# A change to a kernel

A Trainium2 kernel in raw Bass. Each change is traced through the code before it is run; then its result is given, and at the end why.

## The inputs

From the reference program:

~~~python
kernel_name = 'mk_adj_preln_d1_adj_r2_9f0a53'
_drawn_inputs = setup_inputs
def setup_inputs(seed: int=0):
    np.random.seed(seed)
    _w = jnp.asarray
    def _rec_inputs():
        import jax
        import jax.numpy as jnp
        _gk = jax.random.key(seed)
        x = -0.0002928 + 1 * jax.random.normal(jax.random.fold_in(_gk, 1), (64, 128, 128), jnp.float32)
        _w = (1.0 + jnp.arange(128, dtype=jnp.float32)) ** (-0.5)
        _w = _w / _w.mean()
        _pij = jnp.clip(0.03125 * _w[:, None] * _w[None, :], 0.0, 1.0)
        _a = jax.random.uniform(jax.random.fold_in(_gk, 2), (64, 128, 128)) < _pij
        adj = _a.astype(jnp.int32)
        return (x, adj)
    x, adj = _rec_inputs()
    def _L0_gnn_setup():
        import jax, jax.numpy as jnp
        import numpy as np
        OUT = 128
        NUM_LAYERS = 3
        def _gru_cell(inp, h, w_ih, w_hh, b_ih, b_hh):
            gi = inp @ w_ih.T + b_ih
            gh = h @ w_hh.T + b_hh
            i_r, i_z, i_n = jnp.split(gi, 3, axis=-1)
            h_r, h_z, h_n = jnp.split(gh, 3, axis=-1)
            r = jax.nn.sigmoid(i_r + h_r)
            z = jax.nn.sigmoid(i_z + h_z)
            n = jnp.tanh(i_n + r * h_n)
            return (1.0 - z) * n + z * h
        key = jax.random.key(seed)
        ks = jax.random.split(key, 8)
        B, N, D = (32, 256, 128)
        x = jax.random.normal(ks[0], (B, N, D), dtype=jnp.float32)
        adj = jax.random.randint(ks[1], (B, N, N), 0, 2, dtype=jnp.int32)
        s = 1.0 / np.sqrt(OUT)
        weight = jax.random.uniform(ks[2], (NUM_LAYERS, OUT, OUT), jnp.float32, -s, s)
        w_ih = jax.random.uniform(ks[3], (3 * OUT, OUT), jnp.float32, -s, s)
        w_hh = jax.random.uniform(ks[4], (3 * OUT, OUT), jnp.float32, -s, s)
        b_ih = jax.random.uniform(ks[5], (3 * OUT,), jnp.float32, -s, s)
        b_hh = jax.random.uniform(ks[6], (3 * OUT,), jnp.float32, -s, s)
        return {'x': x, 'adj': adj, 'weight': weight, 'w_ih': w_ih, 'w_hh': w_hh, 'b_ih': b_ih, 'b_hh': b_hh}
    _L0_gnn_all = _L0_gnn_setup()
    _L0_gnn_in = {k: v for k, v in _L0_gnn_all.items() if k in ('weight', 'w_ih', 'w_hh', 'b_ih', 'b_hh')}
    del _L0_gnn_all
    return {'x': x, 'adj': adj, 'L0_gnn_weight': _L0_gnn_in['weight'], 'L0_gnn_w_ih': _L0_gnn_in['w_ih'], 'L0_gnn_w_hh': _L0_gnn_in['w_hh'], 'L0_gnn_b_ih': _L0_gnn_in['b_ih'], 'L0_gnn_b_hh': _L0_gnn_in['b_hh']}
def setup_inputs(seed=0):
    import zlib
    import numpy as np
    out = dict(_drawn_inputs(seed))
    spreads = {}
    factors = {}
    for name, (base, spread) in spreads.items():
        noise = np.random.default_rng([zlib.crc32(name.encode()), seed]).standard_normal(out[name].shape)
        drawn = base * np.exp(spread * noise) if base else spread * noise
        out[name] = jnp.asarray(drawn.astype(out[name].dtype))
    for name, factor in factors.items():
        out[name] = (out[name] * factor).astype(out[name].dtype)
    return out
~~~

## The kernel

This version passes the check below. Lines that stand in the diff are not repeated here, as marked.

~~~python
from contextlib import ExitStack
import concourse.bass as bass
from concourse import mybir
F32 = mybir.dt.float32
F16 = mybir.dt.float16
I32 = mybir.dt.int32
ALU = mybir.AluOpType
ACT = mybir.ActivationFunctionType
AX_X = mybir.AxisListType.X
P = 128
GPG = 4
N = GPG * P
LAYERS = 3
R, Z, NN = range(3)
GATES = 3
WHH = LAYERS
SLOTS_W = LAYERS + 1
EPS = 1e-5
H_SCALE = 2.0 ** 11
# ... lines 20 to 78 stand in the diff
        def psum(name):
            return ctx.enter_context(nc.psum_tensor(name, [P, N], F32))
        def sem(name):
            return ctx.enter_context(nc.semaphore(name))
        ps_r, ps_z, ps_hn = psum("ps_r"), psum("ps_z"), psum("ps_hn")
        ps_in = [psum("ps_in0"), psum("ps_in1")]
        ps_u, ps_turn, ps_turn0 = psum("ps_u"), psum("ps_turn"), psum("ps_turn0")
        def halves(bank):
            return bank[:, :].bitcast(F16).rearrange("p (c n) -> p c n", c=2)
        x_all = sb("x_all", [P, graphs * P], F32)
        adj_int = sb("adj_int", [P, graphs * P], I32)
        adj_one = sb("adj_one", [P, graphs * P], F16)
        ident = sb("ident", [P, P], F32)
        ident16 = sb("ident16", [P, P], F16)
        ident_out = sb("ident_out", [P, P], F16)
        wih_rows = sb("wih_rows", [P, GATES, P], F32)
        wl_rows = sb("wl_rows", [P, LAYERS, P], F32)
        wih_t = sb("wih_t", [P, GATES, P], F32)
        wl_t = sb("wl_t", [P, LAYERS, P], F32)
        w_rows = sb("w_rows", [P, GATES, SLOTS_W, P], F32)
        w_hi = sb("w_hi", [P, GATES, SLOTS_W, P], F16)
        w_lo = sb("w_lo", [P, GATES, SLOTS_W, P], F16)
        bias_rows = sb("bias_rows", [2 * GATES, P], F32)
        biases = sb("biases", [P, 2 * GATES], F32)
        bias_ih, bias_hh = biases[:, 0:GATES], biases[:, GATES:2 * GATES]
        w_top = sb("w_top", [P, GATES], F32)
        w_scale = sb("w_scale", [P, GATES], F32)
        back_scale = sb("back_scale", [P, GATES], F32)
        gate_bias = sb("gate_bias", [P, GATES], F32)
# ... lines 108 to 121 stand in the diff
        rn_sb = sb("rn_sb", [P, N], F32)
# ... lines 123 to 128 stand in the diff
        s_rows, s_const, s_wturn, s_whi, s_wlo = (
            sem("s_rows"), sem("s_const"), sem("s_wturn"), sem("s_whi"), sem("s_wlo"))
        s_bn, s_mom, s_var, s_inv, s_normed, s_one = (
            sem("s_bn"), sem("s_mom"), sem("s_var"), sem("s_inv"), sem("s_normed"), sem("s_one"))
        s_hi0, s_nodes0, s_turn0, s_state16_0, s_state0 = (
            sem("s_hi0"), sem("s_nodes0"), sem("s_turn0"), sem("s_state16_0"), sem("s_state0"))
        s_agg, s_uhi, s_ulo = sem("s_agg"), sem("s_uhi"), sem("s_ulo")
        s_pr, s_pn, s_pz = sem("s_pr"), sem("s_pn"), sem("s_pz")
        s_r, s_z, s_rn, s_nsum, s_tanh = sem("s_r"), sem("s_z"), sem("s_rn"), sem("s_nsum"), sem("s_tanh")
        s_diff, s_step, s_state, s_hi, s_lo = (
            sem("s_diff"), sem("s_step"), sem("s_state"), sem("s_hi"), sem("s_lo"))
        s_turn = sem("s_turn")
        s_taken = [None] + [sem(f"s_taken{l}") for l in range(1, LAYERS + 1)]
        block = ctx.enter_context(nc.Block())
        def wait_before(eng, s, value):
# ... lines 144 to 156 stand in the diff
        def _(sp):
# ... lines 158 to 186 stand in the diff
                wh, wl = w_hi[:, gate, slot, :], w_lo[:, gate, slot, :]
                pe.matmul(bank[:, :], wh, hi, start=first, stop=False)
# ... lines 189 to 206 stand in the diff
                        m = pe.transpose(bank[:, s * P:(s + 1) * P], w_rows[:, g, s, :], ident[:, :])
                    m.then_inc(s_wturn, 1)
# ... lines 209 to 233 stand in the diff
                product(ps_z, Z, WHH, hi, lo, True, False)
            def input_part(it):
                hi, lo, s = u16[:, 0, :], u16[:, 1, :], it.layer - 1
# ... lines 237 to 287 stand in the diff
                    act.wait_ge(s_prod, g + 1)
                    act.activation(w_rows[:, g, 0:LAYERS, :].rearrange("p l d -> p (l d)"), bank[:, 0:LAYERS * P],
                                   ACT.Copy, scale=1.0 / U_SCALE).then_inc(s_rows, 1)
                for g, bank in enumerate((ps_r, ps_z, ps_u)):
                    act.wait_ge(s_wturn, g + 1)
                    act.activation(w_hi[:, g, :, :].rearrange("p s e -> p (s e)"), bank[:, :],
                                   ACT.Copy).then_inc(s_whi, 1)
                act.wait_ge(s_const, 3)
# ... lines 296 to 302 stand in the diff
                wait_before(act, s_rn, it.n)
                act.activation(r_sb[:, :], ps_r[:, :], ACT.Sigmoid,
# ... lines 305 to 311 stand in the diff
                act.wait_ge(s_agg, it.n + 1)
# ... lines 313 to 360 stand in the diff
                dve.memset(half_neg[:, :], -0.5).then_inc(s_ident16, 1)
# ... lines 362 to 371 stand in the diff
                                      AX_X, ALU.max, apply_absolute_value=True).then_inc(s_scale, 1)
                dve.wait_ge(s_scale, GATES)
                dve.tensor_scalar(w_top[:, :], w_top[:, :], 2.0 ** -60, 2.0 ** 60, ALU.max, ALU.min).then_inc(s_scale, 1)
                dve.wait_ge(s_scale, GATES + 1)
                top_bits = w_top[:, :].bitcast(I32)
                dve.tensor_scalar(top_bits, top_bits, EXPONENT_BITS, None, ALU.bitwise_and).then_inc(s_scale, 1)
                dve.wait_ge(s_scale, GATES + 2)
                dve.reciprocal(w_scale[:, :], w_top[:, :]).then_inc(s_scale, 1)
                dve.tensor_scalar(back_scale[:, :], w_top[:, :], 1.0 / (W_TOP * H_SCALE), None, ALU.mult).then_inc(s_scale, 1)
                dve.wait_ge(s_scale, GATES + 4)
# ... lines 382 to 391 stand in the diff
                dve.tensor_scalar(bhn_scaled[:, :], bias_hh[:, NN:NN + 1], w_scale[:, NN:NN + 1], W_TOP * H_SCALE,
                                  ALU.mult, ALU.mult).then_inc(s_const, 1)
# ... lines 394 to 424 stand in the diff
                dve.scalar_tensor_tensor(out=u16[:, 1, :], in0=ps_u[:, :], scalar=U_SCALE, in1=u16[:, 0, :],
                                         op0=ALU.mult, op1=ALU.subtract).then_inc(s_ulo, 1)
            def n_sum(it):
                dve.wait_ge(s_r, it.n + 1)
                dve.scalar_tensor_tensor(out=rn_sb[:, :], in0=ps_hn[:, :], scalar=bhn_scaled[:, :], in1=r_sb[:, :],
# ... lines 430 to 493 stand in the diff
                pool.memset(ident[:, :], 0.0).then_inc(s_zero, 1)
# ... lines 495 to 533 stand in the diff
    from concourse.bass_utils import run_bass_kernel_spmd
    nc = bacc.Bacc("TRN2", target_bir_lowering=False, num_devices=1)
    names = ["x", "adj", "L0_gnn_weight", "L0_gnn_w_ih", "L0_gnn_w_hh", "L0_gnn_b_ih", "L0_gnn_b_hh"]
    arrays, args = {}, []
    for name in names:
        a = np.ascontiguousarray(inputs[name])
        arrays[f"in_{name}"] = a
        args.append(nc.dram_tensor(f"in_{name}", a.shape, mybir.dt.from_np(a.dtype), kind="ExternalInput").ap())
    shape = inputs["x"].shape
    args.append(nc.dram_tensor("out_h", shape, F32, kind="ExternalOutput").ap())
    build(nc, *args)
    done = run_bass_kernel_spmd(nc, [arrays], core_ids=[0])
    return done.results[0]["out_h"]
~~~

## The check

Each version is built for the chip and then run in the instruction-level simulator with its race detector on. The run must end, and the outputs must be finite and agree with the reference within bounds. A version can fail by a data race, a semaphore race, a deadlock, NaN or inf, wrong values, a read of memory that it has not written, or a refusal by the build. The simulator fills memory that was never written with NaN and refuses most reads of bytes that still belong to an earlier tile.

## Change 1, to the kernel above

~~~diff
--- before.py
+++ after.py
@@ -20,59 +20,32 @@
 U_SCALE = 2.0 ** -6
 W_TOP = 2.0 ** 13
 EXPONENT_BITS = 0x7F800000
-POS = 2 * LAYERS
+BATCH = 4
+ITEMS = LAYERS * BATCH
+LAG = 3
+STATS_AT = {3: 0, 5: 1, 8: 2, 11: 3}
+NORM_AT = {4: 0, 6: 1, 9: 2, 12: 3}
+SPLIT_AT = {5: 0, 7: 1, 10: 2, 13: 3}
+TURN0_AT = {6: 0, 8: 1, 11: 2, 14: 3}
 class Item:
-    def __init__(self, n, k, layer, ab):
-        self.n, self.layer, self.ab = n, layer, ab
-        self.pair = k - layer
-        self.group = 2 * self.pair + ab
+    def __init__(self, q, m):
+        self.n = q * ITEMS + m
+        self.layer = m % ITEMS // BATCH + 1
+        self.j = m % BATCH
+        self.group = (q + m // ITEMS) * BATCH + self.j
+        self.parity = m % 2
 class Step:
-    def __init__(self, pos, item, back, early, early_before):
-        self.pos, self.item, self.back = pos, item, back
-        self.early, self.early_before = early, early_before
-def slot_items(t, pairs):
-    return [(l, ab) for l in (3, 2, 1) for ab in (0, 1) if 0 <= t - l < pairs]
-def slot_steps(t, k, pairs):
-    first = sum(len(slot_items(s, pairs)) for s in range(t))
-    base = first if isinstance(k, int) else k * POS - (t * POS - first)
-    order = [(s, l, ab) for s in range(max(t - 3, 0), t + 1) for l, ab in slot_items(s, pairs)]
-    here = len(order) - len(slot_items(t, pairs))
-    n_of = {item: i - here for i, item in enumerate(order)}
-    def item(i):
-        if not 0 <= i < len(order):
-            return None
-        s, l, ab = order[i]
-        return Item(base + (i - here), k + (s - t), l, ab)
-    def early(i):
-        if not 0 <= i < len(order):
-            return False
-        s, l, ab = order[i]
-        return l > 1 and n_of.get((s - 1, l - 1, ab), -99) == i - here - 2
-    steps = []
-    for pos in range(POS):
-        l, ab = 3 - pos // 2, pos % 2
-        i = order.index((t, l, ab)) if (t, l, ab) in order else None
-        if i is None:
-            steps.append(Step(pos, None, [None] * 4, False, False))
-        else:
-            steps.append(Step(pos, item(i), [item(i - j) for j in range(4)], early(i), early(i - 1)))
-    return steps
-def drain_steps(t, pairs):
-    order = [(t, l, ab) for l, ab in slot_items(t, pairs)]
-    total = sum(len(slot_items(s, pairs)) for s in range(t + 1))
-    last = [Item(total - len(order) + i, t, l, ab) for i, (_, l, ab) in enumerate(order)]
-    for j in range(1, 4):
-        back = [None] * 4
-        for b in range(j, 4):
-            if 0 <= len(last) - 1 + j - b < len(last):
-                back[b] = last[len(last) - 1 + j - b]
-        yield Step(None, None, back, True, True)
+    def __init__(self, q, m, first=0, last=None):
+        def item(i):
+            return Item(q, i) if i >= first and (last is None or i <= last) else None
+        self.m = m
+        self.item = item(m)
+        self.back = [item(m - i) for i in range(LAG + 1)]
+        self.turned_before = item(m - LAG - 1)
 def build(nc, x, adj, weight, w_ih, w_hh, b_ih, b_hh, out):
     graphs = x.shape[0]
     groups = graphs // GPG
-    pairs = groups // 2
-    steady = range(LAYERS, pairs)
-    last_slot = pairs + LAYERS - 1
+    batches = groups // BATCH
     with ExitStack() as ctx:
         def sb(name, shape, dt):
             return ctx.enter_context(nc.sbuf_tensor(name, shape, dt))
@@ -108,14 +81,14 @@
         neg_scale = sb("neg_scale", [P, 1], F32)
         bhn_scaled = sb("bhn_scaled", [P, 1], F32)
         half_neg = sb("half_neg", [P, GPG], F32)
-        stats = sb("stats", [P, 2, GPG, 6], F32)
-        moments = sb("moments", [P, 2, GPG, 2], F32)
-        var_eps = sb("var_eps", [P, 2, GPG], F32)
-        inv_std = sb("inv_std", [P, 2, GPG], F32)
-        normed = sb("normed", [P, 2, N], F32)
-        state = sb("state", [P, LAYERS + 1, 2, N], F32)
-        state16 = sb("state16", [P, LAYERS + 1, 2, 2, N], F16)
-        nodes16 = sb("nodes16", [P, LAYERS, 2, 2, N], F16)
+        stats = sb("stats", [P, BATCH, GPG, 6], F32)
+        moments = sb("moments", [P, BATCH, GPG, 2], F32)
+        var_eps = sb("var_eps", [P, BATCH, GPG], F32)
+        inv_std = sb("inv_std", [P, BATCH, GPG], F32)
+        normed = sb("normed", [P, BATCH, N], F32)
+        state = sb("state", [P, 2, BATCH, N], F32)
+        state16 = sb("state16", [P, 2, BATCH, 2, N], F16)
+        nodes16 = sb("nodes16", [P, 2, BATCH, 2, N], F16)
         u16 = sb("u16", [P, 2, N], F16)
         r_sb = sb("r_sb", [P, N], F32)
         z_sb = sb("z_sb", [P, 2, N], F32)
@@ -123,6 +96,8 @@
         diff = sb("diff", [P, 2, N], F32)
         step_sb = sb("step_sb", [P, N], F32)
         s_w, s_x, s_adj, s_store = sem("s_w"), sem("s_x"), sem("s_adj"), sem("s_store")
+        s_x_first = [sem(f"s_x_first{j}") for j in range(BATCH)]
+        s_adj_first = [sem(f"s_adj_first{j}") for j in range(BATCH)]
         s_zero, s_ident, s_ident16, s_scale, s_bias = (
             sem("s_zero"), sem("s_ident"), sem("s_ident16"), sem("s_scale"), sem("s_bias"))
         s_wt, s_wt_sb, s_prod = sem("s_wt"), sem("s_wt_sb"), sem("s_prod")
@@ -144,13 +119,14 @@
             if isinstance(value, int) and value <= 0:
                 return
             eng.wait_ge(s, value)
-        def slots(eng, slot):
-            for t in range(steady.start):
-                slot(t, t)
-            with eng.Fori(steady.start, steady.stop) as k:
-                slot(steady.start, k)
-            for t in range(steady.stop, last_slot + 1):
-                slot(t, t)
+        def run(eng, step):
+            for m in range(LAG):
+                step(Step(0, m), 0, False)
+            with eng.Fori(0, batches - 1) as q:
+                for m in range(LAG, ITEMS + LAG):
+                    step(Step(q, m), q, True)
+            for m in range(LAG, ITEMS + LAG):
+                step(Step(batches - 1, m, last=ITEMS - 1), batches - 1, False)
         def group_columns(group):
             return bass.ds(group * N, N)
         @block.sync
@@ -158,29 +134,35 @@
             x_src = x.rearrange("g n d -> n g d")
             adj_src = adj.rearrange("g s t -> s g t")
             out_dst = out.rearrange("g n d -> n g d")
-            pair_graphs = 2 * GPG
-            def load(k):
-                first = k * pair_graphs if isinstance(k, int) else sp.snap(k * pair_graphs)
-                cols = bass.ds(first * P, 2 * N)
-                src = bass.ds(first, pair_graphs)
-                wait_before(sp, s_x, k * 16)
-                wait_before(sp, s_adj, k * 16)
-                sp.dma_start(x_all[:, cols].rearrange("p (g d) -> p g d", d=P), x_src[:, src, :]).then_inc(s_x, 16)
-                if isinstance(k, int):
+            batch_graphs = BATCH * GPG
+            for j in range(BATCH):
+                cols, src = slice(j * N, (j + 1) * N), slice(j * GPG, (j + 1) * GPG)
+                sp.dma_start(x_all[:, cols].rearrange("p (g d) -> p g d", d=P), x_src[:, src, :]).then_inc(s_x_first[j], 16)
+                if j == 0:
                     sp.dma_start(wih_rows[:, :, :], w_ih.rearrange("(g e) f -> e g f", e=P)).then_inc(s_w, 16)
                     sp.dma_start(wl_rows[:, :, :], weight.rearrange("l d f -> d l f")).then_inc(s_w, 16)
-                    sp.dma_start(w_rows[:, :, WHH, :], w_hh.rearrange("(g e) f -> e g f", e=P)).then_inc(s_w, 16)
                     sp.dma_start(bias_rows[0:GATES, :], b_ih.rearrange("(g e) -> g e", e=P)).then_inc(s_w, 16)
                     sp.dma_start(bias_rows[GATES:2 * GATES, :], b_hh.rearrange("(g e) -> g e", e=P)).then_inc(s_w, 16)
+                    sp.dma_start(w_rows[:, :, WHH, :], w_hh.rearrange("(g e) f -> e g f", e=P)).then_inc(s_w, 16)
+                sp.dma_start(adj_int[:, cols].rearrange("p (g d) -> p g d", d=P), adj_src[:, src, :]).then_inc(s_adj_first[j], 16)
+            def load(q):
+                first = q * batch_graphs if isinstance(q, int) else sp.snap(q * batch_graphs)
+                cols, src = bass.ds(first * P, BATCH * N), bass.ds(first, batch_graphs)
+                if not isinstance(q, int):
+                    sp.wait_ge(s_x, (q - 1) * 16)
+                    sp.wait_ge(s_adj, (q - 1) * 16)
+                sp.dma_start(x_all[:, cols].rearrange("p (g d) -> p g d", d=P), x_src[:, src, :]).then_inc(s_x, 16)
                 sp.dma_start(adj_int[:, cols].rearrange("p (g d) -> p g d", d=P), adj_src[:, src, :]).then_inc(s_adj, 16)
-            load(0)
-            with sp.Fori(1, pairs) as k:
-                load(k)
+            load(1)
+            with sp.Fori(2, batches) as q:
+                load(q)
             with sp.Fori(0, groups) as g:
                 sp.wait_ge(s_taken[LAYERS], g + 1)
                 sp.dma_start(out_dst[:, bass.ds(g * GPG, GPG), :],
                              x_all[:, group_columns(g)].rearrange("p (g d) -> p g d", d=P)).then_inc(s_store, 16)
             sp.wait_ge(s_store, groups * 16)
+        def source(it):
+            return 0 if it.layer == 1 else 1
         @block.tensor
         def _(pe):
             def product(bank, gate, slot, hi, lo, first, last):
@@ -189,18 +171,20 @@
                 pe.matmul(bank[:, :], wh, lo, start=False, stop=False)
                 return pe.matmul(bank[:, :], wl, hi, start=False, stop=last)
             def setup():
+                pe.wait_ge(s_ident, 1)
                 pe.wait_ge(s_w, 5 * 16)
-                pe.wait_ge(s_ident, 1)
+                for l in range(LAYERS):
+                    pe.transpose(ps_z[:, l * P:(l + 1) * P], wl_rows[:, l, :], ident[:, :])
+                m = pe.transpose(ps_u[:, 0:2 * GATES], bias_rows[:, :], ident[0:2 * GATES, 0:2 * GATES])
+                m.then_inc(s_wt, 1)
                 for g in range(GATES):
-                    pe.transpose(ps_r[:, g * P:(g + 1) * P], wih_rows[:, g, :], ident[:, :])
-                for l in range(LAYERS):
-                    m = pe.transpose(ps_z[:, l * P:(l + 1) * P], wl_rows[:, l, :], ident[:, :])
-                m = pe.transpose(ps_u[:, 0:2 * GATES], bias_rows[:, :], ident[0:2 * GATES, 0:2 * GATES])
+                    m = pe.transpose(ps_r[:, g * P:(g + 1) * P], wih_rows[:, g, :], ident[:, :])
                 m.then_inc(s_wt, 1)
                 pe.wait_ge(s_wt_sb, 2)
                 for g, bank in enumerate((ps_hn, ps_in[0], ps_in[1])):
                     pe.matmul(bank[:, 0:LAYERS * P], wih_t[:, g, :], wl_t[:, :, :].rearrange("p l d -> p (l d)"),
                               start=True, stop=True).then_inc(s_prod, 1)
+                pe.wait_ge(s_bias, 1)
                 for g, bank in enumerate((ps_r, ps_z, ps_u)):
                     pe.wait_ge(s_rows, GATES + 1 + g)
                     for s in range(SLOTS_W):
@@ -209,25 +193,26 @@
                 pe.wait_ge(s_wlo, GATES)
                 pe.wait_ge(s_ident16, 3)
             def aggregate(it):
-                l, ab = it.layer, it.ab
-                if l == 1:
+                if it.layer == 1:
                     pe.wait_ge(s_nodes0, it.group + 1)
                     pe.wait_ge(s_one, it.group + 1)
                 else:
-                    pe.wait_ge(s_taken[l - 1], it.group + 1)
+                    pe.wait_ge(s_taken[it.layer - 1], it.group + 1)
                 wait_before(pe, s_ulo, it.n)
                 for b in range(GPG):
                     cols = slice(b * P, (b + 1) * P)
                     a = adj_one[:, bass.ds(it.group * N + b * P, P)]
-                    pe.matmul(ps_u[:, cols], nodes16[:, l - 1, ab, 0, cols], a, start=True, stop=False)
-                    m = pe.matmul(ps_u[:, cols], nodes16[:, l - 1, ab, 1, cols], a, start=False, stop=True)
+                    pe.matmul(ps_u[:, cols], nodes16[:, source(it), it.j, 0, cols], a, start=True, stop=False)
+                    m = pe.matmul(ps_u[:, cols], nodes16[:, source(it), it.j, 1, cols], a, start=False, stop=True)
                 m.then_inc(s_agg, 1)
-            def hidden_part(it):
-                hi, lo = (state16[:, it.layer - 1, it.ab, c, :] for c in (0, 1))
+            def hidden_part_r(it):
+                hi, lo = (state16[:, source(it), it.j, c, :] for c in (0, 1))
                 if it.layer == 1:
                     pe.wait_ge(s_state16_0, it.group + 1)
                 wait_before(pe, s_r, it.n)
                 product(ps_r, R, WHH, hi, lo, True, False)
+            def hidden_part(it):
+                hi, lo = (state16[:, source(it), it.j, c, :] for c in (0, 1))
                 wait_before(pe, s_rn, it.n)
                 product(ps_hn, NN, WHH, hi, lo, True, True)
                 wait_before(pe, s_z, it.n)
@@ -237,51 +222,56 @@
                 pe.wait_ge(s_ulo, it.n + 1)
                 product(ps_r, R, s, hi, lo, False, True).then_inc(s_pr, 1)
                 wait_before(pe, s_diff, it.n - 1)
-                product(ps_in[parity(it)], NN, s, hi, lo, True, True).then_inc(s_pn, 1)
+                product(ps_in[it.parity], NN, s, hi, lo, True, True).then_inc(s_pn, 1)
                 product(ps_z, Z, s, hi, lo, False, True).then_inc(s_pz, 1)
-            def turn(it, before):
-                l, ab = it.layer, it.ab
+            def turn(it, st):
                 pe.wait_ge(s_lo, it.n + 1)
+                before = st.turned_before
                 if before is not None:
                     pe.wait_ge(s_taken[before.layer], before.group + 1)
+                else:
+                    pe.wait_ge(s_rn, st.item.n)
                 for b in range(GPG):
                     cols = slice(b * P, (b + 1) * P)
                     for c in (0, 1):
-                        part = state16[:, l, ab, c, cols]
-                        if l < LAYERS:
+                        part = state16[:, 1, it.j, c, cols]
+                        if it.layer < LAYERS:
                             m = pe.transpose(halves(ps_turn)[:, c, cols], part, ident16[:, :])
                         else:
                             m = pe.matmul(ps_turn[:, cols], part, ident_out[:, :], start=(c == 0), stop=(c == 1))
                 m.then_inc(s_turn, 1)
-            def turn_normed(group, ab):
+            def turn_normed(group, j):
                 pe.wait_ge(s_nodes0, group + 1)
                 wait_before(pe, s_state16_0, group)
                 for b in range(GPG):
                     cols = slice(b * P, (b + 1) * P)
                     for c in (0, 1):
-                        m = pe.transpose(halves(ps_turn0)[:, c, cols], nodes16[:, 0, ab, c, cols], ident16[:, :])
+                        m = pe.transpose(halves(ps_turn0)[:, c, cols], nodes16[:, 0, j, c, cols], ident16[:, :])
                 m.then_inc(s_turn0, 1)
-            def slot(t, k):
-                for st in slot_steps(t, k, pairs):
-                    if st.item is not None:
-                        if st.early and st.back[2] is not None:
-                            turn(st.back[2], st.back[3])
-                        aggregate(st.item)
-                        hidden_part(st.item)
-                        input_part(st.item)
-                        if not st.early and st.back[2] is not None:
-                            turn(st.back[2], st.back[3])
-                    if st.pos in (1, 2) and 0 <= t - 1 < pairs:
-                        turn_normed(2 * (k - 1) + st.pos - 1, st.pos - 1)
+            def step(st, q, prepare):
+                it, b3 = st.item, st.back[3]
+                if it is not None:
+                    aggregate(it)
+                    hidden_part_r(it)
+                if b3 is not None:
+                    turn(b3, st)
+                if it is not None:
+                    hidden_part(it)
+                if prepare and st.m in TURN0_AT:
+                    turn_normed((q + 1) * BATCH + TURN0_AT[st.m], TURN0_AT[st.m])
+                elif isinstance(q, int) and q == 0 and st.m < LAG:
+                    turn_normed(st.m + 1, st.m + 1)
+                if it is not None:
+                    input_part(it)
             setup()
-            slots(pe, slot)
-            for st in drain_steps(last_slot, pairs):
-                if st.back[2] is not None:
-                    turn(st.back[2], st.back[3])
+            turn_normed(0, 0)
+            run(pe, step)
         @block.scalar
         def _(act):
             def setup():
-                act.wait_ge(s_wt, 1)
+                act.wait_ge(s_zero, 1)
+                act.activation(r_sb[:, 0:1], ident[:, 0:1], ACT.Sigmoid)
+                act.wait_ge(s_wt, 2)
                 act.activation(wih_t[:, :, :].rearrange("p g e -> p (g e)"), ps_r[:, 0:GATES * P],
                                ACT.Copy).then_inc(s_wt_sb, 1)
                 for g, bank in enumerate((ps_hn, ps_in[0], ps_in[1])):
@@ -296,7 +286,7 @@
             def gate_z(it):
                 act.wait_ge(s_pz, it.n + 1)
                 wait_before(act, s_step, it.n - 1)
-                act.activation(z_sb[:, parity(it), :], ps_z[:, :], ACT.Sigmoid,
+                act.activation(z_sb[:, it.parity, :], ps_z[:, :], ACT.Sigmoid,
                                bias=gate_bias[:, Z:Z + 1], scale=neg_scale[:, :]).then_inc(s_z, 1)
             def gate_r(it):
                 act.wait_ge(s_pr, it.n + 1)
@@ -305,7 +295,7 @@
                                bias=gate_bias[:, R:R + 1], scale=back_scale[:, R:R + 1]).then_inc(s_r, 1)
             def gate_n(it):
                 act.wait_ge(s_nsum, it.n + 1)
-                bank = ps_in[parity(it)]
+                bank = ps_in[it.parity]
                 act.activation(bank[:, :], bank[:, :], ACT.Tanh,
                                bias=biases[:, NN:NN + 1], scale=back_scale[:, NN:NN + 1]).then_inc(s_tanh, 1)
             def u_hi(it):
@@ -313,48 +303,45 @@
                 act.activation(u16[:, 0, :], ps_u[:, :], ACT.Copy, scale=U_SCALE).then_inc(s_uhi, 1)
             def state_hi(it):
                 act.wait_ge(s_state, it.n + 1)
-                act.activation(state16[:, it.layer, it.ab, 0, :], state[:, it.layer, it.ab, :],
-                               ACT.Copy).then_inc(s_hi, 1)
+                act.activation(state16[:, 1, it.j, 0, :], state[:, 1, it.j, :], ACT.Copy).then_inc(s_hi, 1)
             def take_turned(it):
                 act.wait_ge(s_turn, it.n + 1)
-                act.activation(nodes16[:, it.layer, it.ab, :, :].rearrange("p c n -> p (c n)"),
+                act.activation(nodes16[:, 1, it.j, :, :].rearrange("p c n -> p (c n)"),
                                ps_turn[:, :].bitcast(F16), ACT.Copy).then_inc(s_taken[it.layer], 1)
-            def take_normed(group, ab):
+            def take_normed(group, j):
                 act.wait_ge(s_turn0, group + 1)
-                act.activation(state16[:, 0, ab, :, :].rearrange("p c n -> p (c n)"),
+                act.activation(state16[:, 0, j, :, :].rearrange("p c n -> p (c n)"),
                                ps_turn0[:, :].bitcast(F16), ACT.Copy).then_inc(s_state16_0, 1)
-            def slot(t, k):
-                for st in slot_steps(t, k, pairs):
-                    if st.item is not None:
-                        _, b1, b2, b3 = st.back
-                        if b1 is not None:
-                            gate_z(b1)
-                        if st.early:
-                            if b3 is not None and not st.early_before and b3.layer < LAYERS:
-                                take_turned(b3)
-                            state_hi(b2)
-                            if b2.layer < LAYERS:
-                                take_turned(b2)
-                        u_hi(st.item)
-                        if b1 is not None:
-                            gate_n(b1)
-                        if not st.early:
-                            if b2 is not None:
-                                state_hi(b2)
-                            if b3 is not None and not st.early_before and b3.layer < LAYERS:
-                                take_turned(b3)
-                        gate_r(st.item)
-                    if st.pos in (2, 3) and 0 <= t - 1 < pairs:
-                        take_normed(2 * (k - 1) + st.pos - 2, st.pos - 2)
-            setup()
-            slots(act, slot)
-            for st in drain_steps(last_slot, pairs):
-                _, b1, b2, b3 = st.back
+            def normed_hi(group, j):
+                act.wait_ge(s_normed, (group + 1) * GPG)
+                act.activation(nodes16[:, 0, j, 0, :], normed[:, j, :], ACT.Relu).then_inc(s_hi0, 1)
+            def step(st, q, prepare):
+                it, b1, b2, b3 = st.back
                 if b1 is not None:
                     gate_z(b1)
+                if it is not None:
+                    u_hi(it)
+                if b1 is not None:
                     gate_n(b1)
                 if b2 is not None:
                     state_hi(b2)
+                if b3 is not None and b3.layer < LAYERS:
+                    take_turned(b3)
+                if prepare and st.m in SPLIT_AT:
+                    normed_hi((q + 1) * BATCH + SPLIT_AT[st.m], SPLIT_AT[st.m])
+                if it is not None:
+                    gate_r(it)
+                if prepare and st.m in TURN0_AT:
+                    take_normed((q + 1) * BATCH + TURN0_AT[st.m], TURN0_AT[st.m])
+                elif isinstance(q, int) and q == 0 and st.m < LAG:
+                    take_normed(st.m + 1, st.m + 1)
+                    if st.m + 2 < BATCH:
+                        normed_hi(st.m + 2, st.m + 2)
+            setup()
+            normed_hi(0, 0)
+            take_normed(0, 0)
+            normed_hi(1, 1)
+            run(act, step)
         @block.vector
         def _(dve):
             def setup():
@@ -362,10 +349,11 @@
                 dve.wait_ge(s_ident, 1)
                 dve.tensor_copy(ident16[:, :], ident[:, :]).then_inc(s_ident16, 1)
                 dve.tensor_scalar(ident_out[:, :], ident[:, :], 1.0 / H_SCALE, None, ALU.mult).then_inc(s_ident16, 1)
-            def setup_weights():
+            def turn_weights():
                 dve.wait_ge(s_wt, 1)
                 dve.tensor_copy(wl_t[:, :, :].rearrange("p l d -> p (l d)"), ps_z[:, 0:LAYERS * P]).then_inc(s_wt_sb, 1)
                 dve.tensor_copy(biases[:, :], ps_u[:, 0:2 * GATES]).then_inc(s_bias, 1)
+            def scale_weights():
                 for g in range(GATES):
                     dve.wait_ge(s_rows, g + 1)
                     dve.tensor_reduce(w_top[:, g:g + 1], w_rows[:, g, :, :].rearrange("p s d -> p (s d)"),
@@ -382,10 +370,6 @@
                 for g in range(GATES):
                     rows = w_rows[:, g, :, :].rearrange("p s d -> p (s d)")
                     dve.tensor_scalar(rows, rows, w_scale[:, g:g + 1], W_TOP, ALU.mult, ALU.mult).then_inc(s_rows, 1)
-                for g, bank in enumerate((ps_r, ps_z, ps_u)):
-                    dve.wait_ge(s_whi, g + 1)
-                    dve.tensor_tensor(w_lo[:, g, :, :].rearrange("p s e -> p (s e)"), bank[:, :],
-                                      w_hi[:, g, :, :].rearrange("p s e -> p (s e)"), ALU.subtract).then_inc(s_wlo, 1)
                 dve.wait_ge(s_bias, 1)
                 dve.tensor_tensor(gate_bias[:, :], bias_ih, bias_hh, ALU.add).then_inc(s_bias, 1)
                 dve.tensor_scalar(neg_scale[:, :], back_scale[:, Z:Z + 1], -1.0, None, ALU.mult).then_inc(s_const, 1)
@@ -394,31 +378,34 @@
                 dve.wait_ge(s_bias, 2)
                 dve.tensor_scalar(gate_bias[:, Z:Z + 1], gate_bias[:, Z:Z + 1], -1.0, None, ALU.mult).then_inc(s_const, 1)
                 dve.wait_ge(s_const, 3)
+            def split_weights():
+                for g, bank in enumerate((ps_r, ps_z, ps_u)):
+                    dve.wait_ge(s_whi, g + 1)
+                    dve.tensor_tensor(w_lo[:, g, :, :].rearrange("p s e -> p (s e)"), bank[:, :],
+                                      w_hi[:, g, :, :].rearrange("p s e -> p (s e)"), ALU.subtract).then_inc(s_wlo, 1)
             def adjacency(group):
                 dve.tensor_scalar(adj_one[:, group_columns(group)], adj_int[:, group_columns(group)], 0.0, None,
                                   ALU.not_equal).then_inc(s_one, 1)
-            def norm_stats(group, ab):
+            def norm_stats(group, j):
                 for b in range(GPG):
-                    dve.bn_stats(stats[:, ab, b, :], x_all[:, bass.ds(group * N + b * P, P)]).then_inc(s_bn, 1)
+                    dve.bn_stats(stats[:, j, b, :], x_all[:, bass.ds(group * N + b * P, P)]).then_inc(s_bn, 1)
                 dve.wait_ge(s_bn, (group + 1) * GPG)
                 adjacency(group)
                 for b in range(GPG):
-                    dve.bn_aggr(moments[:, ab, b, :], stats[:, ab, b, :]).then_inc(s_mom, 1)
+                    dve.bn_aggr(moments[:, j, b, :], stats[:, j, b, :]).then_inc(s_mom, 1)
                 dve.wait_ge(s_mom, (group + 1) * GPG)
-                dve.tensor_scalar(var_eps[:, ab, :], moments[:, ab, :, 1], EPS, H_SCALE ** -2,
+                dve.tensor_scalar(var_eps[:, j, :], moments[:, j, :, 1], EPS, H_SCALE ** -2,
                                   ALU.add, ALU.mult).then_inc(s_var, 1)
-            def normalise(group, ab):
+            def normalise(group, j):
                 dve.wait_ge(s_inv, group + 1)
                 for b in range(GPG):
-                    dve.tensor_scalar(normed[:, ab, b * P:(b + 1) * P], x_all[:, bass.ds(group * N + b * P, P)],
-                                      moments[:, ab, b, 0:1], inv_std[:, ab, b:b + 1],
+                    dve.tensor_scalar(normed[:, j, b * P:(b + 1) * P], x_all[:, bass.ds(group * N + b * P, P)],
+                                      moments[:, j, b, 0:1], inv_std[:, j, b:b + 1],
                                       ALU.subtract, ALU.mult).then_inc(s_normed, 1)
-            def split_normed(group, ab):
-                dve.wait_ge(s_normed, (group + 1) * GPG)
-                dve.tensor_scalar(nodes16[:, 0, ab, 0, :], normed[:, ab, :], 0.0, None, ALU.max).then_inc(s_hi0, 1)
+            def normed_lo(group, j):
                 dve.wait_ge(s_hi0, group + 1)
-                dve.scalar_tensor_tensor(out=nodes16[:, 0, ab, 1, :], in0=normed[:, ab, :], scalar=0.0,
-                                         in1=nodes16[:, 0, ab, 0, :], op0=ALU.max,
+                dve.scalar_tensor_tensor(out=nodes16[:, 0, j, 1, :], in0=normed[:, j, :], scalar=0.0,
+                                         in1=nodes16[:, 0, j, 0, :], op0=ALU.max,
                                          op1=ALU.subtract).then_inc(s_nodes0, 1)
             def u_lo(it):
                 dve.wait_ge(s_uhi, it.n + 1)
@@ -430,64 +417,64 @@
                                          op0=ALU.add, op1=ALU.mult).then_inc(s_rn, 1)
                 dve.wait_ge(s_rn, it.n + 1)
                 dve.wait_ge(s_pn, it.n + 1)
-                bank = ps_in[parity(it)]
+                bank = ps_in[it.parity]
                 dve.tensor_tensor(bank[:, :], bank[:, :], rn_sb[:, :], ALU.add).then_inc(s_nsum, 1)
             def difference(it):
                 if it.layer == 1:
                     dve.wait_ge(s_state0, it.group + 1)
                 wait_before(dve, s_step, it.n - 1)
                 dve.wait_ge(s_tanh, it.n + 1)
-                dve.scalar_tensor_tensor(out=diff[:, parity(it), :], in0=ps_in[parity(it)][:, :], scalar=H_SCALE,
-                                         in1=state[:, it.layer - 1, it.ab, :], op0=ALU.mult,
+                dve.scalar_tensor_tensor(out=diff[:, it.parity, :], in0=ps_in[it.parity][:, :], scalar=H_SCALE,
+                                         in1=state[:, source(it), it.j, :], op0=ALU.mult,
                                          op1=ALU.subtract).then_inc(s_diff, 1)
             def state_lo(it):
                 dve.wait_ge(s_hi, it.n + 1)
-                dve.tensor_tensor(state16[:, it.layer, it.ab, 1, :], state[:, it.layer, it.ab, :],
-                                  state16[:, it.layer, it.ab, 0, :], ALU.subtract).then_inc(s_lo, 1)
+                dve.tensor_tensor(state16[:, 1, it.j, 1, :], state[:, 1, it.j, :],
+                                  state16[:, 1, it.j, 0, :], ALU.subtract).then_inc(s_lo, 1)
             def result(it):
                 dve.wait_ge(s_turn, it.n + 1)
                 cols = group_columns(it.group)
                 dve.tensor_tensor(x_all[:, cols], ps_turn[:, :], x_all[:, cols], ALU.add).then_inc(s_taken[LAYERS], 1)
-            def slot(t, k):
-                for st in slot_steps(t, k, pairs):
-                    if st.item is not None:
-                        _, b1, b2, b3 = st.back
-                        if b1 is not None:
-                            n_sum(b1)
-                        if st.early:
-                            if b3 is not None and not st.early_before and b3.layer == LAYERS:
-                                result(b3)
-                            state_lo(b2)
-                            if b2.layer == LAYERS:
-                                result(b2)
-                        u_lo(st.item)
-                        if not st.early and b2 is not None:
-                            state_lo(b2)
-                        if b1 is not None:
-                            difference(b1)
-                        if not st.early and b3 is not None and not st.early_before and b3.layer == LAYERS:
-                            result(b3)
-                    if st.pos in (0, 1) and 0 <= t - 1 < pairs:
-                        split_normed(2 * (k - 1) + st.pos, st.pos)
-                    if t < pairs and st.pos in (2, 3):
-                        if st.pos == 2:
-                            dve.wait_ge(s_x, (k + 1) * 16)
-                            dve.wait_ge(s_adj, (k + 1) * 16)
-                        norm_stats(2 * k + st.pos - 2, st.pos - 2)
-                    if t < pairs and st.pos in (4, 5):
-                        normalise(2 * k + st.pos - 4, st.pos - 4)
-                if t == 0:
-                    setup_weights()
-            setup()
-            slots(dve, slot)
-            for st in drain_steps(last_slot, pairs):
-                _, b1, b2, b3 = st.back
+            def prepare_first(j):
+                dve.wait_ge(s_x_first[j], 16)
+                dve.wait_ge(s_adj_first[j], 16)
+                norm_stats(j, j)
+            def step(st, q, prepare):
+                it, b1, b2, b3 = st.back
                 if b1 is not None:
                     n_sum(b1)
-                    difference(b1)
+                if it is not None:
+                    u_lo(it)
                 if b2 is not None:
                     state_lo(b2)
-                    result(b2)
+                if b1 is not None:
+                    difference(b1)
+                if b3 is not None and b3.layer == LAYERS:
+                    result(b3)
+                if prepare:
+                    if st.m in SPLIT_AT:
+                        normed_lo((q + 1) * BATCH + SPLIT_AT[st.m], SPLIT_AT[st.m])
+                    if st.m in STATS_AT:
+                        dve.wait_ge(s_x, (q + 1) * 16)
+                        dve.wait_ge(s_adj, (q + 1) * 16)
+                        norm_stats((q + 1) * BATCH + STATS_AT[st.m], STATS_AT[st.m])
+                    if st.m in NORM_AT:
+                        normalise((q + 1) * BATCH + NORM_AT[st.m], NORM_AT[st.m])
+                elif isinstance(q, int) and q == 0 and st.m + 2 < BATCH:
+                    prepare_first(st.m + 2)
+                    normalise(st.m + 2, st.m + 2)
+                    normed_lo(st.m + 2, st.m + 2)
+            setup()
+            prepare_first(0)
+            turn_weights()
+            normalise(0, 0)
+            prepare_first(1)
+            scale_weights()
+            normalise(1, 1)
+            split_weights()
+            normed_lo(0, 0)
+            normed_lo(1, 1)
+            run(dve, step)
         @block.gpsimd
         def _(pool):
             def setup():
@@ -495,39 +482,40 @@
                 pool.wait_ge(s_zero, 1)
                 pool.affine_select(out=ident[:, :], in_=ident[:, :], compare_op=ALU.not_equal, fill=1.0, base=0,
                                    pattern=[[-1, P]], channel_multiplier=1).then_inc(s_ident, 1)
-            def inverse_std(group, ab):
+                pool.wait_ge(s_ident16, 1)
+            def inverse_std(group, j):
                 pool.wait_ge(s_var, group + 1)
-                pool.tensor_tensor(inv_std[:, ab, :], var_eps[:, ab, :], half_neg[:, :], ALU.pow).then_inc(s_inv, 1)
+                pool.tensor_tensor(inv_std[:, j, :], var_eps[:, j, :], half_neg[:, :], ALU.pow).then_inc(s_inv, 1)
             def new_state(it):
-                l, ab = it.layer, it.ab
                 pool.wait_ge(s_diff, it.n + 1)
                 pool.wait_ge(s_z, it.n + 1)
                 wait_before(pool, s_state, it.n)
-                pool.tensor_tensor(step_sb[:, :], diff[:, parity(it), :], z_sb[:, parity(it), :],
+                pool.tensor_tensor(step_sb[:, :], diff[:, it.parity, :], z_sb[:, it.parity, :],
                                    ALU.mult).then_inc(s_step, 1)
                 pool.wait_ge(s_step, it.n + 1)
-                pool.tensor_tensor(state[:, l, ab, :], state[:, l - 1, ab, :], step_sb[:, :],
+                pool.tensor_tensor(state[:, 1, it.j, :], state[:, source(it), it.j, :], step_sb[:, :],
                                    ALU.add).then_inc(s_state, 1)
-            def state_normed(group, ab):
+            def state_normed(group, j):
                 pool.wait_ge(s_state16_0, group + 1)
-                pool.tensor_tensor(state[:, 0, ab, :], state16[:, 0, ab, 0, :], state16[:, 0, ab, 1, :],
+                pool.tensor_tensor(state[:, 0, j, :], state16[:, 0, j, 0, :], state16[:, 0, j, 1, :],
                                    ALU.add).then_inc(s_state0, 1)
-            def slot(t, k):
-                for st in slot_steps(t, k, pairs):
-                    if st.item is not None and st.back[1] is not None:
-                        new_state(st.back[1])
-                    if st.pos in (2, 3) and 0 <= t - 1 < pairs:
-                        state_normed(2 * (k - 1) + st.pos - 2, st.pos - 2)
-                    if st.pos in (3, 4) and t < pairs:
-                        inverse_std(2 * k + st.pos - 3, st.pos - 3)
-            setup()
-            pool.wait_ge(s_ident16, 1)
-            slots(pool, slot)
-            for st in drain_steps(last_slot, pairs):
+            def step(st, q, prepare):
                 if st.back[1] is not None:
                     new_state(st.back[1])
-def parity(it):
-    return it.ab
+                if prepare:
+                    if st.m in STATS_AT:
+                        inverse_std((q + 1) * BATCH + STATS_AT[st.m], STATS_AT[st.m])
+                    if st.m in TURN0_AT:
+                        state_normed((q + 1) * BATCH + TURN0_AT[st.m], TURN0_AT[st.m])
+                elif isinstance(q, int) and q == 0 and st.m < LAG:
+                    if st.m + 2 < BATCH:
+                        inverse_std(st.m + 2, st.m + 2)
+                    state_normed(st.m + 1, st.m + 1)
+            setup()
+            inverse_std(0, 0)
+            inverse_std(1, 1)
+            state_normed(0, 0)
+            run(pool, step)
 def kernel(**inputs):
     import numpy as np
     from concourse import bacc
~~~

### Trace

1. The hunks, in order.
- Constants and `Item`/`Step`: order becomes batches of 4 groups times 3 layers, with lag 3.
- Buffers: `stats` to `normed` grow to 4 slots. `state`, `state16` and `nodes16` become [source 0 or 1][j].
- Semaphores: `s_x_first[j]` and `s_adj_first[j]` are added.
- `run` replaces `slots`.
- sync: batch 0 loads in quarters, then `load(1)` and a loop from 2.
- tensor: setup order, `hidden_part_r`, `turn` after it, and a new wait on `s_rn`.
- scalar: `setup` gains a wait on `s_zero` and a Sigmoid from `ident[:, 0:1]` into `r_sb[:, 0:1]`; `normed_hi` moves here as Relu.
- vector: setup is split and `normed_lo` is left.
- gpsimd: `wait_ge(s_ident16, 1)` moves into `setup`, with a new step order.

2. Items. There are 64 graphs, so 16 groups, 4 batches and ITEMS = 12. `Item(q, m)` gives n = 12q + m. The prologue runs m = 0, 1, 2. The loop has q = 0..2 with m = 3..14, where m = 12 is layer 1, j 0, group 4(q+1). The last pass has q = 3, m = 3..14, with items up to 11. So n covers 0..47 once, and parity m % 2 equals n % 2 because 12 is even. The counts agree.

3. Loads. `load(1)` raises `s_x` to 16. `load(2)` waits for 16 and `load(3)` for 32. The vector engine waits for `(q + 1) * 16`, which is 16, 32 and 48. Batch 0 uses one semaphore per quarter, with one DMA on each, so no partial counts mix. The five weight DMAs still sum to 80 on `s_w`. Nothing fails here.

4. Does `turn` at m = 3 overwrite `ps_turn` too early? For q = 1 the earlier user is item 11 of batch 0, but `turned_before` is item(-1), which is None. The alternate wait is `s_rn >= 15`. The vector engine issues `result(11)` in step 14 and `n_sum` of n = 14 in the next step 3. The Trainium skill's PSUM page calls the VectorE queue strict FIFO. The increment to 15 belongs to an instruction behind `result`, so it covers the read. For q = 0 the bank is fresh, and `n_sum(2)` needs only PE work of step 2, so there is no cycle.

5. Slot 1 of the state buffers.
- Item 4 (layer 2, j 0) reads `state16[:, 1, 0]`, left by item 0. `state_hi(4)` rewrites it after `s_state >= 5`, which requires `s_z`, hence `s_pz` after `hidden_part(4)`. `turn(0)` came in PE step 3.
- `nodes16[:, 1, 0]`: `take_turned(4)` follows `s_turn >= 5`, behind `aggregate(4)`.
- `state[:, 1, 0]`: `new_state(4)` follows `s_diff >= 5` and `s_z >= 5`. `state_lo(0)` and `state_hi(0)` lie before those instructions on their queues. The in-place add uses equal patterns.

6. Slot 0, next batch. `normed_hi` for j = 0 sits in scalar step 5 after `u_hi(5)`, which waited `s_agg >= 6`, so `aggregate(0)` and the earlier `turn_normed` are behind it. `normed_lo` follows `s_hi0`. `take_normed` at m = 6 follows PE `turn_normed`, which follows `s_nodes0`; the vector engine had passed `difference(0)` and its `s_state0` wait by then, so gpsimd's read of `state16[:, 0, 0]` is done. For j = 3: difference is at step 4, split at 13, turn at 14. These close.

7. Start-up cycle? Vector: `normalise(0)` needs `s_inv`, and gpsimd gives it after `s_var`. `split_weights` needs `s_whi` from scalar setup. `normed_lo(0)` needs `normed_hi(0)`, placed after scalar setup, whose wait for `s_const` is met in `scale_weights`. PE `turn_normed(0, 0)` then meets `s_nodes0 = 1`, scalar takes it, and `normed_hi(1)` frees `normed_lo(1)`. In step 0, `normed_hi(2)` needs `s_normed >= 12`, given by the vector engine's step 0 after gpsimd's `inverse_std(2, 2)`. No cycle.

8. PSUM in setup. PE reuses `ps_z` after `s_wt_sb >= 2` and `ps_u` after `s_bias >= 1`. The copies out of both banks precede those counts. `ps_r` is read by scalar before its `s_wt_sb` increment. Ordered.

9. The added scalar lines: `act.wait_ge(s_zero, 1)` then `act.activation(r_sb[:, 0:1], ident[:, 0:1], ACT.Sigmoid)`. Who writes `ident`, and when? gpsimd has `pool.memset(ident[:, :], 0.0).then_inc(s_zero, 1)`, then `pool.wait_ge(s_zero, 1)`, then `pool.affine_select(out=ident[:, :], in_=ident[:, :], ...).then_inc(s_ident, 1)`. The memset is ordered before the scalar read, so the bytes are written.

10. Is the read ordered with the second write? `affine_select` covers all 128 columns of `ident`, column 0 included. It waits only for `s_zero >= 1`, the same event that releases the scalar engine. The Sigmoid has no `then_inc`, gpsimd does not wait for any scalar increment before the select, and the scalar engine does not wait for `s_ident` before the Sigmoid. The next scalar wait, `s_wt >= 2`, comes after the read. No path joins the two: one is a read, the other a write of `ident[:, 0:1]`, on two engines. The value in `r_sb[:, 0:1]` is overwritten by `gate_r(0)` before use, so the output does not suffer, but the accesses remain unordered.

11. Weighing. The new order of items, buffers and loads closes in every place traced; the riskiest of those, `turn` at m = 3, is held by the `s_rn` wait. The table-warming Sigmoid reads `ident` while `affine_select` may rewrite it, and nothing orders the two on any schedule. It stands at the very start of the kernel, so it should be met first. The forecast is a data race report on `ident`, with values that would otherwise be right.

Verdict before the run: it fails with a data race (chance of passing: 7 in 100).

### Result

The version failed with a data race.

~~~text
RaceCondition: Single-core race (core 0)
WRITE(ident) without proper synchronization with prior op READ(ident) which is Activation instruction #1, but this WRITE is only synchronized with Activation instructions through #0.
Prior Instruction I-1506 : ACT Activation wait:S[s_zero]>=1 out=[dt.float32@r_sb_set:[[512, 128], [1, 1]]] in=[dt.float32@ident_set:[[128, 128], [1, 1]], 0, 1, 0] func=ActivationFunctionType.Sigmoid 
Current Instruction I-2666 :  PL TensorScalarAffineSelect out=[dt.float32@ident_set:[[128, 128], [1, 128]]] in=[R[Pool_val_1065353216_2667], dt.float32@ident_set:[[128, 128], [1, 128]]] base=0 pattern=[[-1, 128]] channel_multiplier=1 compare_op=AluOpType.not_equal fill_value=nan  update:S[s_ident]++1
~~~

## Trying a fix

Step 10 found this fault: the prior READ(ident) is the Sigmoid I-1506, Activation instruction #1, released by `S[s_zero]>=1`, and the unsynchronized WRITE is the gpsimd `affine_select`, I-2666. The read needs `s_ident`, which `affine_select` raises and tensor and vector already wait for.

~~~diff
--- before.py
+++ after.py
@@ -270,5 +270,5 @@
         def _(act):
             def setup():
-                act.wait_ge(s_zero, 1)
+                act.wait_ge(s_ident, 1)
                 act.activation(r_sb[:, 0:1], ident[:, 0:1], ACT.Sigmoid)
                 act.wait_ge(s_wt, 2)
~~~

`s_ident` reaches 1 only when `affine_select` completes, and no printed line writes `ident` afterwards, so the Sigmoid reads settled bytes. The gpsimd engine reaches that increment without the scalar engine, so no wait cycle appears. The write of `r_sb[:, 0:1]` precedes scalar increments that `gate_r(0)` depends on through `s_pr`. What remains is a second fault in the reordered batches that the early stop hid; the traced waits there close. Chance of passing: 88 in 100.

The patched version passed the check.

The pass confirms that waiting for `s_ident` removes the reported race, and no second fault showed. The patched version was not run on a chip. The patch cures the fault and keeps the early Sigmoid, giving up only its possible overlap with `affine_select`. A `then_inc` on the Sigmoid with a gpsimd wait before the select would also order the pair, but would hold back `s_ident`.

## Why change 1 failed

The rule, from the message: accesses to the same bytes, of which one writes, need an order. Before the change, scalar `setup` began with `act.wait_ge(s_wt, 1)` and had no Sigmoid that read `ident`.

On a chip the race is real, since the architecture page has engines synchronise only through semaphores. Its effect is nil by the code: `gate_r(0)` overwrites `r_sb[:, 0:1]` before the first vector read, and the select's result does not depend on the read. Not run on a chip.

The trace in hindsight. The forecast before the failing run was right, and step 10 decided it. Step 9 had correctly shown that the bytes were written before the read. Recounted: items n 0 to 47; `s_x` waits 16, 32 and 48; `s_rn >= 15` at m = 3 for q = 1; `s_w` at 80. These hold.

Step 6 holds for j = 3 as well: item 3's `difference` is reached as `back[1]` at m = 4, and `SPLIT_AT` and `TURN0_AT` give 13 and 14.

The failing run stopped early and settles only the race. The patched version changes one wait and keeps the new order and buffers, so its simulator pass supports the conclusions of steps 4 to 8, though not each argument in them.

To carry over. When an added warm-up instruction borrows an existing buffer as a dummy input, check later writers of that buffer as well as the first one: a wait for the first write does not hold back the second. A later writer on another engine needs a wait on an increment that covers the read, for example from the reader or from a later compute instruction of its engine, or the reader must wait for the later write.
